# A change to a kernel

A Trainium2 kernel in Tile for eight cores. Each change is traced through the code before it is run; then its result is given, and at the end why.

## The reference

~~~python
import numpy as np
import jax
import jax.numpy as jnp
def _softmax(x, axis=-1):
    return jax.nn.softmax(x, axis=axis)
def _gelu(x):
    return jax.nn.gelu(x, approximate=True)
def _silu(x):
    return jax.nn.silu(x)
def _sigmoid(x):
    return jax.nn.sigmoid(x)
def _layernorm(x, axis=-1, eps=1e-05):
    m = jnp.mean(x, axis=axis, keepdims=True)
    v = jnp.var(x, axis=axis, keepdims=True)
    return (x - m) / jnp.sqrt(v + eps)
def _scatter_add(tgt, idx, src, axis=0):
    return tgt.at[idx].add(src)
def _segment_sum(src, seg, n):
    return jax.ops.segment_sum(src, seg, n)
kernel_name = 'mk_sandwich_d1_jaxref_r4_9d0476'
def setup_float32(seed: int=0):
    np.random.seed(seed)
    _w = jnp.asarray
    def _L0_attn_setup():
        import math
        import jax, jax.numpy as jnp
        import numpy as np
        N_HEAD = 16
        def _reference_tuple_inner(x, W_dq, W_uq, W_dkv, W_uk, W_uv, W_o):
            B, T, C = x.shape
            nh = N_HEAD
            hs = C // nh
            kvl = W_dkv.shape[0]
            k_eff = (W_dq.T @ W_uq.T @ W_uk).reshape(nh, hs, kvl)
            v_eff = (W_uv.T @ W_o.T).reshape(kvl, nh, hs).transpose(1, 0, 2)
            c_kv = x @ W_dkv.T
            q = (x @ W_dq.T @ W_uq.T).reshape(B, T, nh, hs).transpose(0, 2, 1, 3)
            q_lat = jnp.einsum('bhtd,hdl->bhtl', q, k_eff)
            attn = jnp.einsum('bhtl,bsl->bhts', q_lat, c_kv) / math.sqrt(hs)
            causal_mask = jnp.triu(jnp.ones((T, T), bool), k=1)
            attn = jnp.where(causal_mask[None, None], -jnp.inf, attn)
            attn = jax.nn.softmax(attn, axis=-1)
            ctx = jnp.einsum('bhts,bsl->bhtl', attn, c_kv)
            y = jnp.einsum('bhtl,hld->bhtd', ctx, v_eff).transpose(0, 2, 1, 3).reshape(B, T, C)
            return (y, c_kv)
        key = jax.random.key(0)
        ks = jax.random.split(key, 7)
        B, T, C = (4, 512, 256)
        QL, KVL = (64, 64)
        s = 0.02
        return {'x': jax.random.normal(ks[0], (B, T, C), jnp.float32), 'W_dq': jax.random.normal(ks[1], (QL, C), jnp.float32) * s, 'W_uq': jax.random.normal(ks[2], (C, QL), jnp.float32) * s, 'W_dkv': jax.random.normal(ks[3], (KVL, C), jnp.float32) * s, 'W_uk': jax.random.normal(ks[4], (C, KVL), jnp.float32) * s, 'W_uv': jax.random.normal(ks[5], (C, KVL), jnp.float32) * s, 'W_o': jax.random.normal(ks[6], (C, C), jnp.float32) * s}
    _L0_attn_in = _L0_attn_setup()
    def _L0_ffn_setup():
        import jax, jax.numpy as jnp
        import numpy as np
        E, K, D, F = (8, 2, 256, 1024)
        EPS = 1e-06
        B, S = (2, 256)
        key = jax.random.key(0)
        ks = jax.random.split(key, 6)
        s_in = 1.0 / np.sqrt(D)
        s_mid = 1.0 / np.sqrt(F)
        return {'x': jax.random.normal(ks[0], (B, S, D), dtype=jnp.float32), 'Wg': jax.random.normal(ks[1], (D, E), dtype=jnp.float32) * s_in, 'gamma': jnp.ones((E, D), dtype=jnp.float32), 'beta': jnp.zeros((E, D), dtype=jnp.float32), 'W1': jax.random.normal(ks[2], (E, D, F), dtype=jnp.float32) * s_in, 'b1': jnp.zeros((E, F), dtype=jnp.float32), 'W2': jax.random.normal(ks[3], (E, F, D), dtype=jnp.float32) * s_mid, 'b2': jnp.zeros((E, D), dtype=jnp.float32)}
    _L0_ffn_in = _L0_ffn_setup()
    _d = {'L0_attn_x': _L0_attn_in['x'], 'L0_attn_W_dq': _L0_attn_in['W_dq'], 'L0_attn_W_uq': _L0_attn_in['W_uq'], 'L0_attn_W_dkv': _L0_attn_in['W_dkv'], 'L0_attn_W_uk': _L0_attn_in['W_uk'], 'L0_attn_W_uv': _L0_attn_in['W_uv'], 'L0_attn_W_o': _L0_attn_in['W_o'], 'L0_ffn_Wg': _L0_ffn_in['Wg'], 'L0_ffn_gamma': _L0_ffn_in['gamma'], 'L0_ffn_beta': _L0_ffn_in['beta'], 'L0_ffn_W1': _L0_ffn_in['W1'], 'L0_ffn_b1': _L0_ffn_in['b1'], 'L0_ffn_W2': _L0_ffn_in['W2'], 'L0_ffn_b2': _L0_ffn_in['b2']}
    _x0 = _d['L0_attn_x']
    _d['L0_attn_x'] = jax.random.normal(jax.random.fold_in(jax.random.key(0), 1), (4, 1024, 256), dtype=_x0.dtype)
    del _x0
    return _d
def reference_float32(L0_attn_x, L0_attn_W_dq, L0_attn_W_uq, L0_attn_W_dkv, L0_attn_W_uk, L0_attn_W_uv, L0_attn_W_o, L0_ffn_Wg, L0_ffn_gamma, L0_ffn_beta, L0_ffn_W1, L0_ffn_b1, L0_ffn_W2, L0_ffn_b2):
    def _L0_attn_ref(x, W_dq, W_uq, W_dkv, W_uk, W_uv, W_o):
        import math
        import jax, jax.numpy as jnp
        import numpy as np
        N_HEAD = 16
        def _reference_tuple_inner(x, W_dq, W_uq, W_dkv, W_uk, W_uv, W_o):
            B, T, C = x.shape
            nh = N_HEAD
            hs = C // nh
            kvl = W_dkv.shape[0]
            k_eff = (W_dq.T @ W_uq.T @ W_uk).reshape(nh, hs, kvl)
            v_eff = (W_uv.T @ W_o.T).reshape(kvl, nh, hs).transpose(1, 0, 2)
            c_kv = x @ W_dkv.T
            q = (x @ W_dq.T @ W_uq.T).reshape(B, T, nh, hs).transpose(0, 2, 1, 3)
            q_lat = jnp.einsum('bhtd,hdl->bhtl', q, k_eff)
            attn = jnp.einsum('bhtl,bsl->bhts', q_lat, c_kv) / math.sqrt(hs)
            causal_mask = jnp.triu(jnp.ones((T, T), bool), k=1)
            attn = jnp.where(causal_mask[None, None], -jnp.inf, attn)
            attn = jax.nn.softmax(attn, axis=-1)
            ctx = jnp.einsum('bhts,bsl->bhtl', attn, c_kv)
            y = jnp.einsum('bhtl,hld->bhtd', ctx, v_eff).transpose(0, 2, 1, 3).reshape(B, T, C)
            return (y, c_kv)
        return _reference_tuple_inner(x, W_dq, W_uq, W_dkv, W_uk, W_uv, W_o)[0]
    def _L0_ffn_ref(x, Wg, gamma, beta, W1, b1, W2, b2):
        import jax, jax.numpy as jnp
        import numpy as np
        E, K, D, F = (8, 2, 256, 1024)
        EPS = 1e-06
        B, S = (2, 256)
        orig_shape = x.shape
        xf = x.reshape(-1, orig_shape[-1])
        scores = xf @ Wg
        w, idx = jax.lax.top_k(scores, K)
        w = jax.nn.softmax(w, axis=-1)
        mu = jnp.mean(xf, axis=-1, keepdims=True)
        var = jnp.var(xf, axis=-1, keepdims=True)
        xhat = (xf - mu) * jax.lax.rsqrt(var + EPS)
        normed = xhat[None, :, :] * gamma[:, None, :] + beta[:, None, :]
        h = jax.nn.relu(jnp.einsum('end,edf->enf', normed, W1) + b1[:, None, :])
        out = jnp.einsum('enf,efd->end', h, W2) + b2[:, None, :] + xf[None, :, :]
        cw = jnp.sum(w[..., None] * jax.nn.one_hot(idx, E, dtype=w.dtype), axis=1)
        y = jnp.einsum('ne,end->nd', cw, out)
        return y.reshape(orig_shape)
    x = L0_attn_x
    x = x + _layernorm(_L0_attn_ref(_layernorm(x, axis=-1), L0_attn_W_dq, L0_attn_W_uq, L0_attn_W_dkv, L0_attn_W_uk, L0_attn_W_uv, L0_attn_W_o), axis=-1)
    x = x + _layernorm(_L0_ffn_ref(_layernorm(x, axis=-1), L0_ffn_Wg, L0_ffn_gamma, L0_ffn_beta, L0_ffn_W1, L0_ffn_b1, L0_ffn_W2, L0_ffn_b2), axis=-1)
    return x
_drawn_inputs = setup_float32
def setup_float32(seed=0):
    import zlib
    import numpy as np
    out = dict(_drawn_inputs(seed))
    spreads = {'L0_ffn_gamma': (1.0, 0.2),
     'L0_ffn_beta': (0.0, 0.348),
     'L0_ffn_b1': (0.0, 0.338),
     'L0_ffn_b2': (0.0, 0.289)}
    factors = {'L0_attn_W_dq': 8.0, 'L0_attn_W_uq': 8.0, 'L0_attn_W_uk': 8.0}
    for name, (base, spread) in spreads.items():
        noise = np.random.default_rng([zlib.crc32(name.encode()), seed]).standard_normal(out[name].shape)
        drawn = base * np.exp(spread * noise) if base else spread * noise
        out[name] = jnp.asarray(drawn.astype(out[name].dtype))
    for name, factor in factors.items():
        out[name] = (out[name] * factor).astype(out[name].dtype)
    return out
def setup_inputs():
    return {k: jnp.asarray(v).astype(jnp.bfloat16) for k, v in setup_float32(0).items()}
def reference(**inputs):
    out = reference_float32(**{k: v.astype(jnp.float32) for k, v in inputs.items()})
    return jax.tree.map(lambda v: v.astype(jnp.bfloat16), out)
~~~

## The kernel

This version passes the check below.

~~~python
import itertools
import numpy as np
import ml_dtypes
import concourse.bass as bass
from concourse import mybir
F32 = mybir.dt.float32
BF16 = mybir.dt.bfloat16
F16 = mybir.dt.float16
ALU = mybir.AluOpType
ACTF = mybir.ActivationFunctionType
AX = mybir.AxisListType
def input_shard_spec():
    return {"L0_attn_x": (("core_a", "core_b"), None, None)}
def kernel(tc, ins, outs):
    nc = tc.nc
    out = outs[0]
    x = ins["L0_attn_x"]
    NE, D, FF = 8, 256, 1024
    C = 112
    p_idx = np.arange(128)
    blk_np = np.repeat((p_idx[:, None] % 64 // 16 == np.arange(4)[None, :])[:, :, None], 128, axis=2)
    blk_np = blk_np.reshape(128, 512).astype(np.float16)
    dm = np.zeros((2, 128, 128), np.float32)
    for hh in range(2):
        dm[hh] = np.where(p_idx[None, :] <= 2 * (p_idx[:, None] % 64) + hh, 0.0, -60000.0)
    dm_np = dm.astype(np.float16)
    tri_np = (p_idx[:, None] < p_idx[None, :]).astype(np.float32)
    pack_np = np.concatenate(
        [tri_np, np.ones((128, 128)), np.tile(np.arange(1, C + 1)[None, :], (128, 1))],
        axis=1,
    ).astype(ml_dtypes.bfloat16)
    dmq_np = np.zeros((2, 128, 1792), np.float32)
    for hh in range(2):
        dmq_np[hh] = np.where(np.arange(1792)[None, :] - 768 <= 2 * p_idx[:, None] + hh, 0.0, -1e30)
    dmq_d = nc.inline_tensor(dmq_np.astype(ml_dtypes.bfloat16), name="c_dmq")
    pack_d = nc.inline_tensor(pack_np, name="c_pack")
    blk_d = nc.inline_tensor(blk_np, name="c_blk")
    dm_d = nc.inline_tensor(dm_np, name="c_dm")
    half = nc.sync.partition_id() % 2
    half_pe = nc.tensor.partition_id() % 2
    with tc.block(schedule_with_timeline_sim=True):
        with (
            tc.sbuf_pool(name="const", bufs=1) as cp,
            tc.sbuf_pool(name="work", bufs=2) as wp,
            tc.sbuf_pool(name="prob", bufs=3) as pp,
            tc.psum_pool(name="ps_s", bufs=2) as ps_s,
            tc.psum_pool(name="ps_o", bufs=2) as ps_o,
            tc.psum_pool(name="ps_m", bufs=1) as ps_m,
            tc.psum_pool(name="ps_f", bufs=1) as ps_f,
        ):
            x_sb = cp.tile([128, 8, 256], BF16, name="x_sb")
            x_own = cp.tile([128, 4, 256], BF16, name="x_own")
            xv = x[0].rearrange("(t p) c -> p t c", p=128)
            nc.sync.dma_start(out=x_sb[:, 0:2, :], in_=xv[:, 0:2, :])
            wdq = cp.tile([64, 256], BF16, name="wdq")
            wdkv = cp.tile([64, 256], BF16, name="wdkv")
            wuq = cp.tile([128, 2, 64], BF16, name="wuq")
            wuk = cp.tile([128, 2, 64], BF16, name="wuk")
            wuv = cp.tile([128, 2, 64], BF16, name="wuv")
            wo = cp.tile([128, 2, 256], BF16, name="wo")
            ident_t = cp.tile([128, 128], BF16, name="ident")
            ident = ident_t[:]
            pack = cp.tile([128, 256 + C], BF16, name="pack")
            tri = pack[:, 0:128]
            ones = pack[:, 128:256]
            iota1 = pack[:, 256 : 256 + C]
            blk = cp.tile([128, 4, 128], F16, name="blk")
            dmask = cp.tile([128, 128], F16, name="dmask")
            xo = x[0].rearrange("(j p h) c -> h p j c", p=128, h=2)
            nc.sync.dma_start(out=wdkv[:], in_=ins["L0_attn_W_dkv"][:])
            nc.sync.dma_start(out=wdq[:], in_=ins["L0_attn_W_dq"][:])
            nc.sync.dma_start(out=wuq[:], in_=ins["L0_attn_W_uq"][:].rearrange("(a p) l -> p a l", p=128))
            nc.sync.dma_start(out=wuk[:], in_=ins["L0_attn_W_uk"][:].rearrange("(a p) l -> p a l", p=128))
            nc.sync.dma_start(out=blk[:], in_=blk_d[:].rearrange("p (i q) -> p i q", i=4))
            nc.sync.dma_start(out=x_sb[:, 2:4, :], in_=xv[:, 2:4, :])
            nc.sync.dma_start(out=dmask[:], in_=dm_d[bass.ds(half, 1), :, :].squeeze(0))
            nc.sync.dma_start(out=wuv[:], in_=ins["L0_attn_W_uv"][:].rearrange("(a p) l -> p a l", p=128))
            nc.sync.dma_start(out=wo[:], in_=ins["L0_attn_W_o"][:].rearrange("(a p) l -> p a l", p=128))
            nhalf = cp.tile([128, 8], F32, name="nhalf")
            nc.gpsimd.memset(nhalf[:], -0.5)
            warm = cp.tile([128, 1], F32, name="warm")
            nc.scalar.activation(warm[:], nhalf[:, 0:1], ACTF.Exp)
            dcol = cp.tile([128, 128], F32, name="dcol")
            nc.gpsimd.iota(
                dcol[:], pattern=[[1, 128]], base=0, channel_multiplier=-1, allow_small_or_imprecise_dtypes=True
            )
            nc.vector.tensor_scalar(ident, dcol[:], 0.0, None, ALU.is_equal)
            wg = cp.tile([128, 2, 8], BF16, name="wg")
            nc.sync.dma_start(out=wg[:], in_=ins["L0_ffn_Wg"][:].rearrange("(a p) e -> p a e", p=128))
            vecs = cp.tile([128, 128], BF16, name="vecs")
            nc.gpsimd.memset(vecs[:], 0.0)
            nc.sync.dma_start(out=vecs[0:16, :], in_=ins["L0_ffn_gamma"][:].rearrange("e (a p) -> (e a) p", p=128))
            nc.sync.dma_start(out=vecs[16:32, :], in_=ins["L0_ffn_beta"][:].rearrange("e (a p) -> (e a) p", p=128))
            nc.sync.dma_start(out=vecs[32:96, :], in_=ins["L0_ffn_b1"][:].rearrange("e (a p) -> (e a) p", p=128))
            b2 = cp.tile([8, 256], BF16, name="b2")
            nc.sync.dma_start(out=b2[:], in_=ins["L0_ffn_b2"][:])
            nc.sync.dma_start(out=x_sb[:, 4:8, :], in_=xv[:, 4:8, :])
            nc.sync.dma_start(out=x_own[:], in_=xo[bass.ds(half, 1), :, :, :].squeeze(0))
            nc.sync.dma_start(out=pack[:], in_=pack_d[:])
            w1 = cp.tile([128, NE, 2, FF], BF16, name="w1")
            w2 = cp.tile([128, NE, 8, D], BF16, name="w2")
            for e in range(NE):
                nc.sync.dma_start(out=w1[:, e], in_=ins["L0_ffn_W1"][e].rearrange("(a p) f -> p a f", p=128))
                nc.sync.dma_start(out=w2[:, e], in_=ins["L0_ffn_W2"][e].rearrange("(a p) d -> p a d", p=128))
            ident16 = cp.tile([128, 128], F16, name="ident16")
            nc.vector.tensor_scalar(ident16[:], dcol[:], 0.0, None, ALU.is_equal)
            v_aug = cp.tile([128, 8, 16, 17], BF16, name="v_aug")
            nc.gpsimd.memset(v_aug[:, :, :, 16:17], 1.0)
            def rpow(dst, src, eps):
                n = src.shape[-1]
                t = wp.tile([128, 8], F32, name="rp_t")
                nc.vector.tensor_scalar(t[:, 0:n], src, eps, None, ALU.add)
                nc.gpsimd.tensor_tensor(dst, t[:, 0:n], nhalf[:, 0:n], ALU.pow)
            with tc.high_priority(offset=-3000):
                wz = cp.tile([128, 128], BF16, name="wz")
                nc.vector.memset(wz[:], 0.0)
                wu = ps_o.tile([128, 128], F32, name="o")
                for _ in range(100):
                    nc.tensor.matmul(wu[:], lhsT=wz[:], rhs=wz[:], start=True, stop=True)
            wT = cp.tile([128, 2, 128], BF16, name="wT")
            pw = ps_f.tile([128, 2, 128], BF16, tag="f")
            for a in range(2):
                nc.tensor.transpose(pw[:, a, 0:64], wdq[:, a * 128 : (a + 1) * 128], ident[0:64, 0:64])
                nc.tensor.transpose(pw[:, a, 64:128], wdkv[:, a * 128 : (a + 1) * 128], ident[0:64, 0:64])
            nc.scalar.copy(wT[:], pw[:])
            wuqT = cp.tile([64, 2, 128], BF16, name="wuqT")
            pu = ps_m.tile([64, 2, 128], BF16, tag="m")
            for a in range(2):
                nc.tensor.transpose(pu[:, a, :], wuq[:, a, :], ident)
            nc.scalar.copy(wuqT[:], pu[:])
            z16 = cp.tile([64, 64], F16, name="z16")
            pz = ps_f.tile([64, 64], F32, tag="f")
            for a in range(2):
                nc.tensor.matmul(pz[:], lhsT=wuq[:, a, :], rhs=wuk[:, a, :], start=(a == 0), stop=(a == 1))
            nc.scalar.copy(z16[:], pz[:])
            mk = cp.tile([64, 256], F16, name="mk")
            pm = ps_m.tile([64, 256], F32, tag="m")
            nc.tensor.matmul(pm[:], lhsT=z16[:], rhs=wdq[:], start=True, stop=True)
            nc.scalar.copy(mk[:], pm[:])
            woT = cp.tile([128, 2, 256], BF16, name="woT")
            veff = cp.tile([64, 256], F16, name="veff")
            def prep_veff():
                pwo = ps_f.tile([128, 2, 256], BF16, tag="f")
                for a in range(2):
                    for b in range(2):
                        nc.tensor.transpose(pwo[:, a, b * 128 : (b + 1) * 128], wo[:, b, a * 128 : (a + 1) * 128], ident)
                nc.scalar.copy(woT[:], pwo[:])
                pv = ps_m.tile([64, 256], F32, tag="m")
                for a in range(2):
                    nc.tensor.matmul(pv[:], lhsT=wuv[:, a, :], rhs=woT[:, a, :], start=(a == 0), stop=(a == 1))
                nc.scalar.copy(veff[:], pv[:])
            vecT = cp.tile([128, 96], F32, name="vecT")
            gbT = cp.tile([128, 2, 2, 8], F32, name="gbT")
            def prep_vecs():
                pvt = ps_f.tile([128, 128], BF16, tag="f")
                nc.tensor.transpose(pvt[:], vecs[:], ident)
                nc.vector.tensor_copy(vecT[:], pvt[:, 0:96])
                nc.gpsimd.tensor_copy(gbT[:], vecT[:, 0:32].rearrange("p (n e a) -> p n a e", n=2, a=2))
            kT = cp.tile([128, 2, 1024], F16, name="kT")
            qm_all = cp.tile([128, 4, 2, 4, 128], F16, name="qm_all")
            def prep(j):
                on_act = nc.scalar.copy
                on_dve = nc.vector.tensor_copy
                early = on_act if j < 2 else on_dve
                h = wp.tile([128, 2, 256], F16, name="h")
                mv = wp.tile([128, 2, 2], F32, name="mv")
                rs = wp.tile([128, 2], F32, name="rs")
                for u in range(2):
                    st = wp.tile([128, 6], F32, name="st")
                    nc.vector.bn_stats(out=st[:], in_=x_sb[:, 2 * j + u, :])
                    nc.vector.bn_aggr(out=mv[:, u, :], in_=st[:])
                rpow(rs[:], mv[:, :, 1], 1e-5)
                if j == 0:
                    for u in range(2):
                        nc.vector.tensor_scalar(
                            h[:, u, :], x_sb[:, 2 * j + u, :], mv[:, u, 0:1], rs[:, u : u + 1], ALU.subtract, ALU.mult
                        )
                else:
                    nmr = wp.tile([128, 2], F32, name="nmr")
                    nc.vector.scalar_tensor_tensor(nmr[:], mv[:, :, 0], -1.0, rs[:], ALU.mult, ALU.mult)
                    for u in range(2):
                        nc.gpsimd.tensor_scalar(
                            h[:, u, :], x_sb[:, 2 * j + u, :], rs[:, u : u + 1], nmr[:, u : u + 1], ALU.mult, ALU.add
                        )
                ph = ps_f.tile([128, 2, 256], F16, tag="f")
                for u in range(2):
                    for a in range(2):
                        nc.tensor.transpose(
                            ph[:, a, u * 128 : (u + 1) * 128], h[:, u, a * 128 : (a + 1) * 128], ident16[:]
                        )
                hT = wp.tile([128, 2, 256], F16, name="hT")
                if j < 2:
                    on_dve(hT[:, 0], ph[:, 0])
                    on_act(hT[:, 1], ph[:, 1])
                else:
                    on_dve(hT[:], ph[:])
                pc = ps_m.tile([64, 256], F32, tag="m")
                for a in range(2):
                    nc.tensor.matmul(pc[:], lhsT=wT[:, a, 64:128], rhs=hT[:, a, :], start=(a == 0), stop=(a == 1))
                pa = ps_f.tile([64, 128], F32, tag="f")
                for a in range(2):
                    own = hT[:, a, :].rearrange("p (q h) -> p q h", h=2)[:, :, bass.ds(half_pe, 1)]
                    nc.tensor.matmul(
                        pa[:], lhsT=wT[:, a, 0:64], rhs=own.rearrange("p q h -> p (q h)"), start=(a == 0), stop=(a == 1)
                    )
                ca = wp.tile([64, 256], F16, name="ca")
                on_dve(ca[:], pc[:])
                aq = wp.tile([64, 128], F16, name="aq")
                early(aq[:], pa[:])
                pq = ps_m.tile([128, 2, 128], F32, tag="m")
                for g in range(2):
                    nc.tensor.matmul(pq[:, g, :], lhsT=wuqT[:, g, :], rhs=aq[:], start=True, stop=True)
                pk = ps_f.tile([128, 2, 256], F32, tag="f")
                for g in range(2):
                    nc.tensor.matmul(pk[:, g, :], lhsT=mk[:, g * 128 : (g + 1) * 128], rhs=ca[:], start=True, stop=True)
                qT = wp.tile([128, 2, 128], F16, name="qT")
                for g in range(2):
                    on_dve(qT[:, g], pq[:, g])
                early(kT[:, 0, j * 256 : (j + 1) * 256], pk[:, 0, :])
                qm = qm_all[:, j]
                for g in range(2):
                    eng = nc.gpsimd if (j > 0 and g == 1) else nc.vector
                    eng.tensor_tensor(
                        qm[:, g], qT[:, g, :].unsqueeze(1).to_broadcast([128, 4, 128]), blk[:], ALU.mult
                    )
                    if g == 0:
                        early(kT[:, 1, j * 256 : (j + 1) * 256], pk[:, 1, :])
                if j == 0:
                    prep_veff()
                pvv = ps_m.tile([128, 2, 256], F32, tag="m")
                for u in range(2):
                    nc.tensor.matmul(pvv[:, u, :], lhsT=ca[:, u * 128 : (u + 1) * 128], rhs=veff[:], start=True, stop=True)
                on_act(v_aug[:, 2 * j : 2 * j + 2, :, 0:16], pvv[:].rearrange("p u (h d) -> p u h d", d=16))
            pend = [cp.tile([128, 16, 128], BF16, name=f"pend{i}") for i in range(2)]
            def attention(j, hook=None):
                qm = qm_all[:, j]
                o = [ps_o.tile([128, 512], F32, name="o") for _ in range(2)]
                first = [True, True]
                chunks = [(kb, g) for kb in range(2 * j + 1) for g in range(2)] + [(2 * j + 1, None)]
                def scores(kb, g):
                    s = ps_s.tile([128, 2, 512], F32, name="s", offset=0, bufs=2)
                    end = g is None
                    masked = kb >= 2 * j
                    rows = [slice(0, 64), slice(64, 128)]
                    keys = slice(kb * 128, (kb + 1) * 128)
                    for gg in range(2) if end else (g,):
                        for r in range(2):
                            nc.tensor.matmul(
                                s[:, r, gg * 256 : (gg + 1) * 256] if end else s[:, r, :],
                                lhsT=kT[rows[r], gg, keys],
                                rhs=qm[rows[r], gg, :, 64:128] if end else qm[rows[r], gg, :, :],
                                start=(gg == 0 or not end),
                                stop=not masked,
                                skip_group_check=end,
                            )
                    if masked:
                        for r in range(2):
                            nh = 8 if end else 4
                            nc.tensor.matmul(
                                s[:, r, :].rearrange("p (i q) -> p i q", i=nh)[:, :, 0:64],
                                lhsT=dmask[rows[r], :],
                                rhs=ident16[rows[r], rows[r]].unsqueeze(1).to_broadcast([64, nh, 64]),
                                start=False,
                                stop=True,
                                skip_group_check=end,
                            )
                    if not end:
                        p = pp.tile([128, 8, 128], BF16, name="p")
                        nc.scalar.activation(
                            p[:], s[:].rearrange("p a (i q) -> p (a i) q", q=128), ACTF.Exp, scale=0.25
                        )
                    else:
                        p = pend[j % 2]
                        nc.scalar.activation(
                            p[:, :, 64:128], s[:].rearrange("p a (i q) -> p (a i) q", q=64), ACTF.Exp, scale=0.25
                        )
                    return p
                def pvmm(kb, g, p, last):
                    if g is None:
                        heads = [8 * gg + 4 * r + i for r in range(2) for gg in range(2) for i in range(4)]
                    else:
                        heads = range(8 * g, 8 * g + 8)
                    for n, hd in enumerate(heads):
                        for r in range(2):
                            nc.tensor.matmul(
                                o[r][:, 17 * hd : 17 * hd + 17],
                                lhsT=p[64 * r : 64 * r + 64, n, :],
                                rhs=v_aug[64 * r : 64 * r + 64, kb, hd, :],
                                start=first[r],
                                stop=last,
                                skip_group_check=True,
                            )
                            first[r] = False
                prev = None
                for c in chunks:
                    p = scores(*c)
                    if prev is not None:
                        pvmm(*prev, False)
                    if hook is not None:
                        hook()
                    prev = (*c, p)
                pvmm(*prev, True)
                return o
            x1 = cp.tile([128, 4, 256], F32, name="x1")
            xf = cp.tile([128, 4, 256], F32, name="xf")
            xh = cp.tile([128, 4, 256], F16, name="xh")
            cw16 = cp.tile([128, 4, 8], F16, name="cw16")
            mask = cp.tile([128, 4, 8], BF16, name="mask")
            oh = cp.tile([128, 4, NE, C], BF16, name="oh")
            iota8 = cp.tile([128, 8], F32, name="iota8")
            nc.gpsimd.iota(iota8[:], pattern=[[1, 8]], base=0, channel_multiplier=0, allow_small_or_imprecise_dtypes=True)
            rl_all = cp.tile([128, 4, 16], F32, name="rl_all")
            pos_all = cp.tile([128, 4, 8], BF16, name="pos_all")
            ehalf = cp.tile([128, 3], F32, name="ehalf")
            nc.gpsimd.memset(ehalf[:, 0:2], -0.5)
            nc.gpsimd.memset(ehalf[:, 2:3], 0.5)
            etile = cp.tile([128, 1], F32, name="etile")
            nc.gpsimd.memset(etile[:], float(np.e))
            def at(t, j):
                return t[:, j] if isinstance(j, int) else t[:, bass.ds(j, 1)].squeeze(1)
            def post(j, o, fb=None):
                x1j, xoj = at(x1, j), at(x_own, j)
                if fb is None:
                    rl, xfj, xhj, cwj = rl_all[:, j, :], xf[:, j, :], xh[:, j, :], cw16[:, j, :]
                else:
                    rl, xfj, xhj, cwj = fb
                if fb is None:
                    os_t = wp.tile([128, 16, 17], F32, name="os", bufs=1)
                    o1 = wp.tile([128, 272], F32, name="o1", bufs=1)
                    nc.scalar.copy(o1[:], o[1][:, 0:272])
                    nc.vector.tensor_tensor(os_t[:].rearrange("p h d -> p (h d)"), o[0][:, 0:272], o1[:], ALU.add)
                    o = os_t
                nc.vector.reciprocal(rl, o[:, :, 16])
                y = wp.tile([128, 16, 16], F32, name="y")
                nc.vector.tensor_tensor(y[:], o[:, :, 0:16], rl.unsqueeze(2).to_broadcast([128, 16, 16]), ALU.mult)
                yf = y[:].rearrange("p h d -> p (h d)")
                st = wp.tile([128, 6], F32, name="st2")
                mv = wp.tile([128, 2], F32, name="mv2")
                rs = wp.tile([128, 1], F32, name="rs2")
                nc.vector.bn_stats(out=st[:], in_=yf)
                nc.vector.bn_aggr(out=mv[:], in_=st[:])
                rpow(rs[:], mv[:, 1:2], 1e-5)
                nc.vector.scalar_tensor_tensor(x1j, yf, rs[:, 0:1], xoj, ALU.mult, ALU.add)
                nsh = wp.tile([128, 1], F32, name="nsh")
                nc.vector.scalar_tensor_tensor(nsh[:], mv[:, 0:1], -1.0, rs[:], ALU.mult, ALU.mult)
                st1 = wp.tile([128, 6], F32, name="st3")
                mv1 = wp.tile([128, 2], F32, name="mv3")
                nc.vector.bn_stats(out=st1[:], in_=x1j)
                nc.vector.bn_aggr(out=mv1[:], in_=st1[:])
                vv = wp.tile([128, 3], F32, name="vv")
                pw3 = wp.tile([128, 3], F32, name="pw3")
                nc.vector.tensor_scalar(
                    vv[:, 1:3], mv1[:, 1:2].to_broadcast([128, 2]), 1.0 + 1e-6, 1e-11, ALU.mult, ALU.add
                )
                nc.vector.tensor_scalar(vv[:, 0:1], mv1[:, 1:2], 1e-5, None, ALU.add)
                nc.gpsimd.tensor_tensor(pw3[:], vv[:], ehalf[:], ALU.pow)
                r1 = pw3[:, 0:1]
                nc.vector.tensor_scalar(xhj, x1j, mv1[:, 0:1], pw3[:, 1:2], ALU.subtract, ALU.mult)
                rinv = wp.tile([128, 1], F32, name="rinv")
                nc.vector.tensor_tensor(rinv[:], r1, pw3[:, 2:3], ALU.mult)
                nmr = wp.tile([128, 1], F32, name="nmr1")
                nc.vector.scalar_tensor_tensor(nmr[:], mv1[:, 0:1], -1.0, r1, ALU.mult, ALU.mult)
                nc.gpsimd.tensor_scalar(xfj, x1j, r1, nmr[:, 0:1], ALU.mult, ALU.add)
                nc.gpsimd.tensor_scalar(x1j, x1j, 1.0, nsh[:, 0:1], ALU.mult, ALU.add)
                px = ps_m.tile([128, 2, 128], F16, tag="m")
                for a in range(2):
                    nc.tensor.transpose(px[:, a, :], xhj[:, a * 128 : (a + 1) * 128], ident16[:])
                xhT = wp.tile([128, 2, 128], F16, name="xhT")
                nc.vector.tensor_copy(xhT[:], px[:])
                pg = ps_m.tile([128, 8], F32, tag="m")
                for a in range(2):
                    nc.tensor.matmul(pg[:], lhsT=xhT[:, a, :], rhs=wg[:, a, :], start=(a == 0), stop=(a == 1))
                top = wp.tile([128, 8], F32, name="top")
                nc.vector.max(out=top[:], in_=pg[:])
                ix = wp.tile([128, 8], mybir.dt.uint32, name="ix")
                nc.vector.max_index(out=ix[:], in_max=top[:], in_values=pg[:])
                ixf = wp.tile([128, 2], F32, name="ixf")
                nc.vector.tensor_copy(ixf[:], ix[:, 0:2])
                m1 = wp.tile([128, 8], F32, name="m1")
                nc.vector.tensor_scalar(m1[:], iota8[:], ixf[:, 0:1], None, ALU.is_equal)
                if fb is None:
                    msk = mask[:, j, :]
                else:
                    msk_t = wp.tile([128, 8], BF16, name="msk_fb")
                    msk = msk_t[:]
                nc.vector.scalar_tensor_tensor(msk, iota8[:], ixf[:, 1:2], m1[:], ALU.is_equal, ALU.add)
                def weights():
                    dlt = wp.tile([128, 1], F32, name="dlt")
                    nc.vector.tensor_scalar(dlt[:], top[:, 1:2], top[:, 0:1], rinv[:, 0:1], ALU.subtract, ALU.mult)
                    ex = wp.tile([128, 1], F32, name="ex")
                    nc.gpsimd.tensor_tensor(ex[:], etile[:], dlt[:], ALU.pow)
                    wts = wp.tile([128, 2], F32, name="wts")
                    nc.vector.tensor_scalar(wts[:, 1:2], ex[:], 1.0, None, ALU.add)
                    nc.vector.reciprocal(wts[:, 0:1], wts[:, 1:2])
                    nc.vector.tensor_tensor(wts[:, 1:2], ex[:], wts[:, 0:1], ALU.mult)
                    m2 = wp.tile([128, 8], F32, name="m2")
                    nc.vector.tensor_scalar(m2[:], iota8[:], ixf[:, 1:2], wts[:, 1:2], ALU.is_equal, ALU.mult)
                    nc.vector.scalar_tensor_tensor(cwj, m1[:], wts[:, 0:1], m2[:], ALU.mult, ALU.add)
                if fb is not None:
                    weights()
                    return
                pr = ps_m.tile([128, 8], F32, tag="m")
                nc.tensor.matmul(pr[:], lhsT=tri, rhs=mask[:, j, :], start=True, stop=(j % 2 == 0))
                if j % 2 == 1:
                    nc.tensor.matmul(pr[:], lhsT=ones, rhs=mask[:, j - 1, :], start=False, stop=True)
                pos = pos_all[:, j, :]
                nc.vector.scalar_tensor_tensor(pos, pr[:], 1.0, mask[:, j, :], ALU.add, ALU.mult)
                for n in range(2):
                    nc.vector.tensor_tensor(
                        oh[:, j, 4 * n : 4 * n + 4],
                        iota1.unsqueeze(1).to_broadcast([128, 4, C]),
                        pos[:, 4 * n : 4 * n + 4].unsqueeze(2).to_broadcast([128, 4, C]),
                        ALU.is_equal,
                    )
                weights()
            acc = cp.tile([128, 4, 256], F32, name="acc")
            outb = cp.tile([128, 4, 256], BF16, name="outb")
            def ffn(j0, late):
                tiles = (j0, j0 + 1)
                def fm(n, shape, dt):
                    if late and n:
                        return ps_m.tile(shape, dt, name="late", tag="m")
                    return ps_f.tile(shape, dt, name="early", tag="f")
                def evac_copy(dst, src):
                    if late:
                        nc.scalar.copy(dst, src)
                    else:
                        nc.vector.tensor_copy(dst, src)
                xn = wp.tile([128, 2, NE, C], BF16, name="xn", bufs=1)
                for hf in range(2):
                    for a in range(2):
                        px = fm(a, [128, 4, C], F32)
                        for n, j in enumerate(tiles):
                            nc.tensor.matmul(
                                px[:],
                                lhsT=xh[:, j, a * 128 : (a + 1) * 128],
                                rhs=oh[:, j, 4 * hf : 4 * hf + 4, :],
                                start=(n == 0),
                                stop=(n == 1),
                            )
                        if late and hf == 0 and a == 1:
                            for i in range(4):
                                e = 4 * hf + i
                                ga = vecT[:, 2 * e + a : 2 * e + a + 1]
                                be = vecT[:, 16 + 2 * e + a : 17 + 2 * e + a]
                                nc.scalar.activation(xn[:, a, e, :], px[:, i, :], ACTF.Identity, bias=be, scale=ga)
                        else:
                            gb = [
                                gbT[:, n, a, 4 * hf : 4 * hf + 4].unsqueeze(2).to_broadcast([128, 4, C])
                                for n in range(2)
                            ]
                            xg = wp.tile([128, 4, C], F32, name="xg")
                            nc.vector.tensor_tensor(xg[:], px[:], gb[0], ALU.mult)
                            nc.gpsimd.tensor_tensor(xn[:, a, 4 * hf : 4 * hf + 4, :], xg[:], gb[1], ALU.add)
                        yield
                oht = wp.tile([128, 2, NE, 128], BF16, name="oht", bufs=2)
                cwT = wp.tile([8, 2, 128], F16, name="cwT")
                pws = ps_f.tile([128, 8], F32, tag="f")
                for e in range(NE):
                    for n, j in enumerate(tiles):
                        nc.tensor.matmul(
                            pws[0:C, e : e + 1], lhsT=oh[:, j, e, :], rhs=cw16[:, j, e : e + 1], start=(n == 0), stop=(n == 1)
                        )
                wsl = wp.tile([128, 8], F32, name="wsl")
                nc.vector.tensor_copy(wsl[0:C, :], pws[0:C, :])
                for n, j in enumerate(tiles):
                    pt = fm(n, [128, NE, 128], BF16)
                    for e in range(NE):
                        nc.tensor.transpose(pt[0:C, e, :], oh[:, j, e, :], ident)
                    evac_copy(oht[0:C, n], pt[0:C])
                    pct = fm(1 - n, [8, 128], F16)
                    nc.tensor.transpose(pct[:], cw16[:, j, :], ident16[:])
                    evac_copy(cwT[:, n, :], pct[:])
                    yield
                eo = wp.tile([128, NE, 256], BF16, name="eo", bufs=2)
                if late:
                    late_tiles.extend((xn, wsl, cwT, eo))
                def mm1(e):
                    hT = wp.tile([128, 8, C], BF16, name="hT_ffn", bufs=3)
                    for hf in range(2):
                        pht = ps_s.tile([128, 4, C], F32, name="h", offset=0, bufs=4)
                        ph = pht[:]
                        for i in range(4):
                            f = 4 * hf + i
                            for a in range(2):
                                nc.tensor.matmul(
                                    ph[:, i, :],
                                    lhsT=w1[:, e, a, f * 128 : (f + 1) * 128],
                                    rhs=xn[:, a, e, :],
                                    start=(a == 0),
                                    stop=(a == 1),
                                )
                        if hf == 0:
                            b1h = vecT[:, 32 + 8 * e : 36 + 8 * e].unsqueeze(2).to_broadcast([128, 4, C])
                            nc.vector.tensor_tensor(hT[:, 0:4, :], ph, b1h, ALU.add)
                            nc.vector.tensor_scalar(hT[:, 0:4, :], hT[:, 0:4, :], 0.0, None, ALU.max)
                        else:
                            for i in range(4):
                                f = 4 + i
                                b1c = vecT[:, 32 + 8 * e + f : 33 + 8 * e + f]
                                nc.scalar.activation(hT[:, f, :], ph[:, i, :], ACTF.Relu, bias=b1c)
                    return hT
                def mm2(e, hT):
                    po = ps_o.tile([128, 256], F32, name="o")
                    for f in range(8):
                        nc.tensor.matmul(
                            po[0:C, :], lhsT=hT[:, f, :], rhs=w2[:, e, f, :], start=(f == 0), stop=(f == 7)
                        )
                    nc.scalar.activation(eo[0:C, e, :], po[0:C, :], ACTF.Copy, scale=wsl[0:C, e : e + 1])
                hT = mm1(0)
                for e in range(NE):
                    nxt = mm1(e + 1) if e + 1 < NE else None
                    yield
                    mm2(e, hT)
                    hT = nxt
                    yield
                for n, j in enumerate(tiles):
                    py = (ps_f if n == 0 else ps_m).tile([128, 256], F32, tag="f" if n == 0 else "m")
                    nc.tensor.matmul(py[:], lhsT=cwT[:, n, :], rhs=b2[:], start=True, stop=False)
                    for e in range(NE):
                        nc.tensor.matmul(
                            py[:], lhsT=oht[0:C, n, e, :], rhs=eo[0:C, e, :], start=False, stop=(e == NE - 1)
                        )
                    nc.vector.tensor_tensor(acc[:, j, :], py[:], xf[:, j, :], ALU.add)
                    yield
            LO, HI = 2.0**-100, 2.0**110
            flag = cp.tile([128, 1], mybir.dt.int32, name="flag")
            late_tiles = []
            def guard():
                ok = wp.tile([128, 96], BF16, name="ok", bufs=1)
                t = wp.tile([128, 64], F32, name="ok_t", bufs=1)
                rl = rl_all[:].rearrange("p j h -> p (j h)")
                nc.vector.tensor_scalar(t[:], rl, 1.0 / HI, None, ALU.is_ge)
                nc.vector.scalar_tensor_tensor(ok[:, 0:64], rl, 1.0 / LO, t[:], ALU.is_le, ALU.mult)
                nc.vector.tensor_scalar(
                    ok[:, 64:96], pos_all[:].rearrange("p j e -> p (j e)"), float(C), None, ALU.is_le
                )
                red = wp.tile([128, 1], BF16, name="ok_red", bufs=1)
                nc.vector.tensor_reduce(red[:], ok[:], AX.X, ALU.min)
                pf = ps_m.tile([128, 1], F32, tag="m")
                nc.tensor.matmul(pf[:], lhsT=ones, rhs=red[:], start=True, stop=True)
                nc.vector.tensor_scalar(flag[:], pf[:], 127.5, None, ALU.is_lt)
                return nc.values_load(flag[0:1, 0:1], min_val=0, max_val=1)
            def fallback():
                dmq = oh[:, 0:2].rearrange("p j e c -> p (j e c)")
                nc.sync.dma_start(out=dmq, in_=dmq_d[bass.ds(half, 1), :, :].squeeze(0))
                sm = x_sb[:].rearrange("p t c -> p (t c)").bitcast(F32)
                p = pend[1][:].rearrange("p a b -> p (a b)")[:, 0:1024]
                hTf = pend[0][:].rearrange("p (f b) c -> p f (b c)", b=2)[:, :, 0:128]
                qz = wp.tile([128, 2, 128], F16, name="qz", bufs=1)
                nc.vector.memset(qz[:], 0.0)
                qf = qm_all[:].rearrange("p j g i q -> p (j g i) q")
                oS = wp.tile([128, 16, 17], F32, name="oS", bufs=1)
                with tc.For_i(0, 4, 1) as j:
                    with tc.For_i(0, 2, 1) as g, tc.For_i(0, 4, 1) as i:
                        for r in range(2):
                            rows = slice(64 * r, 64 * r + 64)
                            hd = g * 8 + i + 4 * r
                            nc.vector.tensor_copy(
                                qz[rows, r, :], qf[rows, bass.ds(j * 8 + g * 4 + i, 1), :].squeeze(1)
                            )
                            s = ps_s.tile([128, 1024], F32, name="s", offset=0, bufs=2)
                            for c0 in (0, 512):
                                nc.tensor.matmul(
                                    s[:, c0 : c0 + 512],
                                    lhsT=qz[:, r, :],
                                    rhs=kT[:, bass.ds(g, 1), c0 : c0 + 512].squeeze(1),
                                    start=True,
                                    stop=True,
                                )
                            nc.vector.tensor_tensor(sm, s[:], dmq[:, bass.ds(768 - j * 256, 1024)], ALU.add)
                            mx = wp.tile([128, 1], F32, name="mx_fb")
                            nc.vector.tensor_reduce(mx[:], sm, AX.X, ALU.max)
                            nmx = wp.tile([128, 1], F32, name="nmx_fb")
                            nc.vector.tensor_scalar(nmx[:], mx[:], -0.25, None, ALU.mult)
                            nc.scalar.activation(p, sm, ACTF.Exp, bias=nmx[:, 0:1], scale=0.25)
                            ppt = ps_f.tile([128, 8, 128], BF16, tag="f")
                            for b in range(8):
                                nc.tensor.transpose(ppt[:, b, :], p[:, b * 128 : (b + 1) * 128], ident)
                            pT = pp.tile([128, 8, 128], BF16, name="p")
                            nc.vector.tensor_copy(pT[:], ppt[:])
                            oh_ps = ps_m.tile([128, 17], F32, tag="m")
                            for b in range(8):
                                nc.tensor.matmul(
                                    oh_ps[:],
                                    lhsT=pT[:, b, :],
                                    rhs=v_aug[:, b, bass.ds(hd, 1), :].squeeze(1),
                                    start=(b == 0),
                                    stop=(b == 7),
                                )
                            nc.vector.tensor_copy(oS[:, bass.ds(hd, 1), :].squeeze(1), oh_ps[:])
                    rl = wp.tile([128, 16], F32, name="rl_fb")
                    xff = wp.tile([128, 256], F32, name="fin")
                    xhf = wp.tile([128, 256], F16, name="xh_fb")
                    cwb = wp.tile([128, 8], F16, name="cw_fb")
                    post(j, oS, (rl[:], xff[:], xhf[:], cwb[:]))
                    cwf = wp.tile([128, 8], F32, name="cwf_fb", bufs=1)
                    nc.vector.tensor_copy(cwf[:], cwb[:])
                    pct = ps_m.tile([8, 128], F16, tag="m")
                    nc.tensor.transpose(pct[:], cwb[:], ident16[:])
                    ct = wp.tile([8, 128], F16, name="ct_fb")
                    nc.vector.tensor_copy(ct[:], pct[:])
                    py = ps_f.tile([128, 256], F32, tag="f")
                    nc.tensor.matmul(py[:], lhsT=ct[:], rhs=b2[:], start=True, stop=True)
                    nc.vector.tensor_tensor(at(acc, j), py[:], xff[:], ALU.add)
                    px = ps_m.tile([128, 2, 128], F16, tag="m")
                    for a in range(2):
                        nc.tensor.transpose(px[:, a, :], xhf[:, a * 128 : (a + 1) * 128], ident16[:])
                    xhT = wp.tile([128, 2, 128], F16, name="xhT")
                    nc.vector.tensor_copy(xhT[:], px[:])
                    with tc.For_i(0, NE, 1) as e:
                        xnf = wp.tile([128, 2, 128], BF16, name="xnf")
                        for a in range(2):
                            ga = vecT[:, bass.ds(2 * e + a, 1)]
                            be = vecT[:, bass.ds(16 + 2 * e + a, 1)]
                            nc.vector.tensor_scalar(xnf[:, a, :], xhT[:, a, :], ga, be, ALU.mult, ALU.add)
                        w1e = w1[:].rearrange("p e a f -> p (e a) f")
                        w2e = w2[:].rearrange("p e f d -> p (e f) d")
                        for f in range(8):
                            ph = ps_f.tile([128, 128], F32, tag="f")
                            for a in range(2):
                                nc.tensor.matmul(
                                    ph[:],
                                    lhsT=w1e[:, bass.ds(2 * e + a, 1), f * 128 : (f + 1) * 128].squeeze(1),
                                    rhs=xnf[:, a, :],
                                    start=(a == 0),
                                    stop=(a == 1),
                                )
                            nc.vector.tensor_scalar(
                                hTf[:, f, :], ph[:], vecT[:, bass.ds(32 + 8 * e + f, 1)], 0.0, ALU.add, ALU.max
                            )
                        po = ps_f.tile([128, 256], F32, tag="f")
                        for f in range(8):
                            nc.tensor.matmul(
                                po[:],
                                lhsT=hTf[:, f, :],
                                rhs=w2e[:, bass.ds(8 * e + f, 1), :].squeeze(1),
                                start=(f == 0),
                                stop=(f == 7),
                            )
                        nc.vector.scalar_tensor_tensor(
                            at(acc, j), po[:], cwf[:, bass.ds(e, 1)], at(acc, j), ALU.mult, ALU.add
                        )
                nc.vector.tensor_copy(xf[:, 2:4, :], acc[:, 2:4, :])
                for t in late_tiles:
                    nc.vector.memset(t[:], 0.0)
            def final(j):
                st = wp.tile([128, 6], F32, name="st4")
                mv = wp.tile([128, 2], F32, name="mv4")
                rs = wp.tile([128, 1], F32, name="rs4")
                nc.vector.bn_stats(out=st[:], in_=acc[:, j, :])
                nc.vector.bn_aggr(out=mv[:], in_=st[:])
                rpow(rs[:], mv[:, 1:2], 1e-5)
                t = wp.tile([128, 256], F32, name="fin")
                nc.vector.tensor_scalar(t[:], acc[:, j, :], mv[:, 0:1], None, ALU.subtract)
                nc.vector.scalar_tensor_tensor(outb[:, j, :], t[:], rs[:, 0:1], x1[:, j, :], ALU.mult, ALU.add)
            every = [cp.tile([128, 8, 256], BF16, name=f"every{j}") for j in range(4)]
            def exchange(cc, j):
                cc.remote_dma_broadcast_einops(
                    every[j][:], outb[:, j, :], remote_sem=cc.sems[j], repeat="R p f -> S p R f"
                )
                cc.wait_inc(cc.sems[j], 16, acquire=[every[j][:]])
                eng = nc.sync if j % 2 == 0 else nc.scalar
                eng.dma_start(
                    out=out.rearrange("b (j p h) c -> j p b (h c)", p=128, h=2)[j],
                    in_=every[j][:].rearrange("p (b h) c -> p b (h c)", h=2),
                )
            prep(0)
            for t in pend:
                nc.gpsimd.memset(t[:, :, 0:64], 0.0)
            prep(1)
            o = attention(0)
            prep(2)
            prep(3)
            post(0, o)
            o = attention(1)
            prep_vecs()
            post(1, o)
            o2 = attention(2)
            post(2, o2)
            o3 = attention(3)
            with tc.high_priority():
                post(3, o3)
                bad = guard()
            early, late = ffn(0, False), ffn(2, True)
            for _ in range(22):
                next(early)
            for _ in range(11):
                next(late)
            for _ in early:
                pass
            with tc.If(bad):
                fallback()
            with tc.collective(replica_groups=[list(range(8))], shared_outs=[t[:] for t in every], sems=4) as cc:
                final(0)
                exchange(cc, 0)
                final(1)
                exchange(cc, 1)
                for _ in range(12):
                    next(late)
                final(2)
                exchange(cc, 2)
                for _ in late:
                    pass
                final(3)
                exchange(cc, 3)
~~~

## The check

Each version is built for the chip and then run in the instruction-level simulator with its race detector on. The run must end, and the outputs must be finite and agree with the reference within bounds. A version can fail by a data race, a semaphore race, a deadlock, NaN or inf, wrong values, a read of memory that it has not written, or a refusal by the build. The simulator fills memory that was never written with NaN and refuses most reads of bytes that still belong to an earlier tile. Tile gives a tile its slot at its first write; tiles of one tag take their slots in the order in which the code first writes them, while other ready work may be reordered; a deadlock over slots is found when the kernel is built. The race detector takes semaphore waits and drains, with what follows from them, as order. Queue order serves between TensorE's matmuls and transposes, except in the row-tile case below; on another engine it does not order a compute instruction's write after an earlier compute instruction's read, whatever the distance. It also counts as data races, when nothing orders them, two engines on one PSUM bank and 32-partition quadrant, reads included; two matmuls from different row tiles of one tiling mode into one bank and quadrant; and two Pool instructions in which different Q7 cores both read or both write the same 16 partitions, the cores being counted from each operand's start partition. A wait on an engine's compute instruction covers its earlier compute instructions. Most reads of SBUF or PSUM bytes last written under another tensor's name are refused, padding included.

## Change 1, to the kernel above

~~~diff
--- before.py
+++ after.py
@@ -112,11 +112,11 @@
                 nc.vector.tensor_scalar(t[:, 0:n], src, eps, None, ALU.add)
                 nc.gpsimd.tensor_tensor(dst, t[:, 0:n], nhalf[:, 0:n], ALU.pow)
             with tc.high_priority(offset=-3000):
-                wz = cp.tile([128, 128], BF16, name="wz")
+                wz = cp.tile([128, 240], BF16, name="wz")
                 nc.vector.memset(wz[:], 0.0)
                 wu = ps_o.tile([128, 128], F32, name="o")
                 for _ in range(100):
-                    nc.tensor.matmul(wu[:], lhsT=wz[:], rhs=wz[:], start=True, stop=True)
+                    nc.tensor.matmul(wu[:], lhsT=wz[:, 0:128], rhs=wz[:, 0:128], start=True, stop=True)
             wT = cp.tile([128, 2, 128], BF16, name="wT")
             pw = ps_f.tile([128, 2, 128], BF16, tag="f")
             for a in range(2):
@@ -232,7 +232,7 @@
                     nc.tensor.matmul(pvv[:, u, :], lhsT=ca[:, u * 128 : (u + 1) * 128], rhs=veff[:], start=True, stop=True)
                 on_act(v_aug[:, 2 * j : 2 * j + 2, :, 0:16], pvv[:].rearrange("p u (h d) -> p u h d", d=16))
             pend = [cp.tile([128, 16, 128], BF16, name=f"pend{i}") for i in range(2)]
-            def attention(j, hook=None):
+            def attention(j):
                 qm = qm_all[:, j]
                 o = [ps_o.tile([128, 512], F32, name="o") for _ in range(2)]
                 first = [True, True]
@@ -296,8 +296,11 @@
                     p = scores(*c)
                     if prev is not None:
                         pvmm(*prev, False)
-                    if hook is not None:
-                        hook()
+                        for r in range(2):
+                            nc.tensor.matmul(
+                                o[r][:, 272:512], lhsT=wz[:, 0:128], rhs=wz[:], start=False, stop=False,
+                                skip_group_check=True,
+                            )
                     prev = (*c, p)
                 pvmm(*prev, True)
                 return o
~~~

### Trace

1. The diff, hunk by hunk.
- `wz` widens from [128, 128] to [128, 240] BF16, so 256 to 480 bytes per partition in the bufs=1 pool `const`. The 100 warm-up matmuls into `wu` now slice `wz[:, 0:128]` for both operands.
- `attention` loses its parameter `hook`.
- The `hook()` call goes. In its place, inside `if prev is not None`, two matmuls per trip write `o[r][:, 272:512]`, one for each `r`, with `start=False, stop=False`. They touch the two banks of tag "o" in `ps_o` and read `wz`.

2. Parameter removal. The callers are `attention(0)`, `attention(1)`, `attention(2)` and `attention(3)`; none passes a hook. The old body therefore never ran `hook()`, and no wait or write leaves with it.

3. Who writes the new columns of `wz`? `nc.vector.memset(wz[:], 0.0)` covers all 240 columns under the same name, before any matmul reads them. Tile derives the wait from that write to the first TensorE read. The pool has bufs=1 and nothing else writes `wz`, so it still holds zeros in `attention(3)`.

4. Operands. `lhsT=wz[:, 0:128]` is K=128, M=128 and `rhs=wz[:]` is K=128, N=240. The output is 128 partitions by 512-272=240 columns of F32. Both operands are BF16 in SBUF from partition 0. Each `o` tile is [128, 512] F32, 2048 bytes, exactly one bank, and columns 272 to 511 are bytes 1088 to 2047 of it. No bank edge is crossed, and 240 is below the limit of 512. The warm-up remains 128 by 128.

5. Space. Adding up the printed tiles gives about 147,712 bytes for `const`, 50,688 for `work` and 6,144 for `prob`, near 204,544 per partition. About 208 KiB is usable. The growth of 224 bytes leaves roughly 8 KiB. No PSUM tile is added.

6. Trips of `attention(0)`. Chunks are (0,0), (0,1), (1,None). Trip 1: `prev` is None, so scores only, no new matmul. Trip 2: `pvmm` of (0,0) issues heads 0 to 7, where n=0, r=0 has `start=True` into `o[0]` and n=0, r=1 has it into `o[1]`; then the two new matmuls follow. Trip 3: `pvmm` of (0,1), heads 8 to 15, then two more. After the loop, `pvmm(*prev, True)` runs for kb=1. For `attention(3)` there are 7*2+1=15 chunks, hence 14 trips with new matmuls, and the last `pvmm` still comes after all of them.

7. Do the new writes damage the partial sums? Head columns end at 17*15+17=272, so 272:512 is disjoint from them. With `start=False` the new matmul clears no bits. The Trainium skill's PSUM page says that a matmul without `first_mm` overwrites where the bit is clear and adds where it is set, and that bits are kept per quadrant and column. After the one `start=True` in a bank, all its bits are clear except those of the head columns written since. The first new matmul therefore overwrites 272:512 with zeros, and each later one adds 0 to 0. The bits it sets belong to columns 272 to 511 only, so the heads 8 to 15 written next still find theirs clear and overwrite.

8. Could the new matmul run before the `start=True` one? It depends on neither `p` nor `v_aug`, so by data alone it is ready while ScalarE is still at Exp. If it went first it could add onto the former tenant of the bank, such as the previous `o`. In the code it stands after `pvmm` in the same tile and the same bank, and dependencies within a PSUM tile are kept at bank level, with two TensorE instructions held in queue order. The existing scheme needs that same order, since one `start=True` clears the bits for 16 heads in disjoint columns. On that order the first write of the tile, and with it the slot, remains that of the `pvmm`.

9. Row tiles. `pvmm` takes `p[64 * r : 64 * r + 64, ...]`, so `o[0]` receives the row tile at 0 and `o[1]` the one at 64, both in 64-row mode. The new matmul has K=128 and takes all rows. Does that make two row tiles meet in one bank? The check names different row tiles of one tiling mode. A K=128 matmul is the only row tile of its own mode and shares array rows with either half, so it is not a second tile beside that half. In 64-row mode, `o[0]` still sees only rows 0 to 63 and `o[1]` only rows 64 to 127. Queue order serves between them. The PSUM page also gives the hazard as row tiles of one mode meeting in one bank and quadrant.

10. Bank conflicts with other engines. Readers of `o` are `nc.scalar.copy(o1[:], o[1][:, 0:272])` and the VectorE add of `o[0][:, 0:272]` in `post`. In issue order both follow the last `pvmm`, which follows every new matmul on TensorE. Matmuls complete in program order according to the TensorE page, so the wait on the last `pvmm` covers the new ones. The next `attention` reuses the banks after those readers release them.

11. Does anything read columns 272 to 511? Both reads stop at 272, and later tenants `po` begin with `start=(f == 0)` and read only `po[0:C, :]`. The group left without a stop is exempted by `skip_group_check=True`. Zeros multiplied by zeros leave nothing non-finite.

12. Slots and deadlock. The number and order of tiles of tags "o", "s" and "p" do not change. The extra matmuls wait for nothing beyond the memset and their own tile, so no new cycle forms.

13. Weighing. No fault stands. The riskiest access is the `start=False` write to `o[r][:, 272:512]`. What closes it is `start=first[r]` in the preceding `pvmm`, which clears the bank first, together with same-bank queue order and the readers' bound of 272. The remaining doubt is scheduling ahead of `pvmm` or how the detector views mixed row sizes. The forecast is that the version will pass.

Verdict before the run: it passes the check (chance of passing: 87 in 100).

### Result

The version passed the check.

## Why change 1 passed

A near version produced NaN or inf:

~~~text
concourse.bass_interp.WorkerFailure: Worker process crashed during simulation: 1 (exit code 1), 2 (exit code 1), 3 (exit code 1), 4 (exit code 1), 5 (exit code 1), 6 (exit code 1), 7 (exit code 1), 8 (exit code 1)
Worker 1 raised bass_rust.NonfiniteError: rl_all_323 has 16384 nonfinite elements, 50%
(The other workers' errors are in this exception's `raised`, and on stderr.)
~~~

From that version to this one:

~~~diff
--- before.py
+++ after.py
@@ -297,8 +297,9 @@
                     if prev is not None:
                         pvmm(*prev, False)
-                    for r in range(2):
-                        nc.tensor.matmul(
-                            o[r][:, 272:512], lhsT=wz[:, 0:128], rhs=wz[:], start=True, stop=True, skip_group_check=True
-                        )
+                        for r in range(2):
+                            nc.tensor.matmul(
+                                o[r][:, 272:512], lhsT=wz[:, 0:128], rhs=wz[:], start=False, stop=False,
+                                skip_group_check=True,
+                            )
                     prev = (*c, p)
                 pvmm(*prev, True)
~~~

The easiest place to break was the accumulation state of the two "o" banks. The rule comes from the Trainium skill's PSUM page: a matmul that opens a group clears the written-bits of the whole 2 KiB bank in the quadrants it writes, and a later matmul overwrites wherever the bit is clear. Here `o[r][:, 272:512]` is written with `start=False` after `pvmm(*prev, False)`, so the only clear in each bank is `start=first[r]`. Head columns 0:272 keep their bits and keep adding.

The near version used `start=True`. In the last trip it cleared both banks just before `pvmm(*prev, True)`. That call covers all 16 heads with `pend`, whose columns 0:64 were set by `nc.gpsimd.memset(t[:, :, 0:64], 0.0)`. Overwriting instead of adding left zero denominators for queries 0 to 63, and `nc.vector.reciprocal(rl, o[:, :, 16])` gives inf there.

Those are 64 of 128 partitions, for every head: the reported 50%. The tile has 128*4*16 = 8192 elements, so the printed 16384 is not a count over the tile itself: it is half of the 128*16*16 = 32768 elements that `rl.unsqueeze(2).to_broadcast([128, 16, 16])` covers for one j.

On a chip. No chip run of this version is shown, and a pass in the simulator leaves that open.

The trace in hindsight. Step 7 decided it: "With `start=False` the new matmul clears no bits", with columns 272:512 disjoint from the heads. Steps 6 and 8 place the write after the clearing `pvmm`. Recounted: 15 chunks and 14 writing trips for j=3; 147,712 + 50,688 + 6,144 = 204,544 bytes, where 147,712 is the pool before the 224 added bytes, leaving about 8,000. Step 9 rested partly on a guess about how the detector treats a full-height matmul between 64-row ones; the pass settles that for the checker only. The scheduling doubt of step 8 is settled for this build.

To carry over. When a filler matmul is added to a PSUM bank that holds an open accumulation, check its start flag first: disjoint columns do not protect partial sums from a bank-wide clear of the written-bits.
